# A change to a kernel

A Trainium2 kernel in raw Bass. Each change is traced through the code before it is run; then its result is given, and at the end why.

## The inputs

From the reference program:

~~~python
kernel_name = 'mk_dlrm_tower_d1_rec_r8_107fd1'
~~~

The reference program's inputs, by name, type and shape:

~~~text
dense_ctx: float32 [2048, 16]
ids: int32 [2048, 39]
tbl_0: float32 [125000, 64]
tbl_1: float32 [1250, 64]
tbl_2: float32 [1000, 64]
tbl_3: float32 [1000, 64]
tbl_4: float32 [1000, 64]
tbl_5: float32 [1000, 64]
tbl_6: float32 [1250, 64]
tbl_7: float32 [1250, 64]
tbl_8: float32 [1250, 64]
tbl_9: float32 [1000, 64]
tbl_10: float32 [1000, 64]
tbl_11: float32 [1250, 64]
tbl_12: float32 [1000, 64]
tbl_13: float32 [125000, 64]
tbl_14: float32 [12500, 64]
tbl_15: float32 [1250, 64]
tbl_16: float32 [1250, 64]
tbl_17: float32 [12500, 64]
tbl_18: float32 [125000, 64]
tbl_19: float32 [1000, 64]
tbl_20: float32 [1250, 64]
tbl_21: float32 [1000, 64]
tbl_22: float32 [12500, 64]
tbl_23: float32 [12500, 64]
tbl_24: float32 [1250, 64]
tbl_25: float32 [1250, 64]
tbl_26: float32 [1000, 64]
tbl_27: float32 [1250, 64]
tbl_28: float32 [1250, 64]
tbl_29: float32 [1250, 64]
tbl_30: float32 [1250, 64]
tbl_31: float32 [1250, 64]
tbl_32: float32 [12500, 64]
tbl_33: float32 [1250, 64]
tbl_34: float32 [1000, 64]
tbl_35: float32 [1250, 64]
tbl_36: float32 [1000, 64]
tbl_37: float32 [12500, 64]
tbl_38: float32 [12500, 64]
W_top1: float32 [144, 512]
b_top1: float32 [512]
W_top2: float32 [512, 256]
b_top2: float32 [256]
W_top3: float32 [256, 1]
L0_rec_inner_w: float32 [128, 39]
~~~

## The kernel

This version passes the check below.

~~~python
from contextlib import ExitStack
import concourse.bass as bass
import numpy as np
from concourse import mybir
F32 = mybir.dt.float32
BF16 = mybir.dt.bfloat16
F16 = mybir.dt.float16
F32R = mybir.dt.float32r
I32 = mybir.dt.int32
ALU = mybir.AluOpType
ACT = mybir.ActivationFunctionType
AX = mybir.AxisListType
P = 128
B, F, E, U = 2048, 39, 64, 128
D, H1, H2 = 16, 512, 256
TB = 128
NB = 2 * TB
STEPS = B // NB
KP = 125
PAIR_CH = [8] * 6 + [10] * 3
PAIRS = len(PAIR_CH)
N_ONEHOT = 2 * PAIRS
MAX_CH = max(PAIR_CH)
PARTS = 3
J = 3
EG = 22
PITCH = J * EG
KT = J * F
G = 4
UNITS = -(-EG // G)
SIZE = [min(G, EG - G * u) for u in range(UNITS)]
SIDES = 2
STEP_UNITS = SIDES * UNITS
ORDER = [(u, (j,)) for u in range(UNITS - 1) for j in range(J)] + [(UNITS - 1, (0, 1))]
QUADS = len(ORDER) // 2
LAST_QUAD = [max(n for n, o in enumerate(ORDER) if o[0] == u) // 2 for u in range(UNITS)]
XR = 3
XS = 3
MOVES = 3
SQ = 2
SUMS = QUADS // 2
SUM_E = E // SUMS
OHR = 3
STAGES = 4
DUP = 2
IDR = 3
JOBS = [
    ("look", (0, 0), -0.9), ("look", (0, 1), -0.5), ("look", (1, 0), 1.4), ("look", (1, 1), 1.9),
    ("mlp", 0, 3), ("look", (2, 0), 3.8), ("look", (2, 1), 4.3), ("look", (3, 0), 6), ("look", (3, 1), 6.5),
    ("mlp", 1, 7.2), ("look", (4, 0), 8.4), ("look", (4, 1), 8.9), ("mlp", 2, 10), ("look", (5, 0), 10.6),
    ("look", (5, 1), 11.1), ("mlp", 3, 11.8), ("look", (6, 0), 12.8), ("look", (6, 1), 13.3),
    ("look", (7, 0), 15), ("look", (7, 1), 15.5), ("look", (8, 0), 17.2), ("look", (8, 1), 17.7),
]
assert len(JOBS) % 2 == 0
LEAD = 5.2
START = -4
WIDE = (slice(0, 112), slice(112, KP))
HALF = EG // SIDES
PAIR_AT = [[HALF * h + HALF * n / len(ORDER) for n in range(len(ORDER))] for h in range(SIDES)]
TURN_AT = [[max(PAIR_AT[h][3 * u] - LEAD, HALF * h + 0.3 * u - 3.6) for u in range(UNITS)] for h in range(SIDES)]
TURN_LAG = 0.2
HIGH_LAG = -0.1
LOW_LAG = 0.5
STACK_LAG = 0.6
IDX_AT = 1.5
DENSE_AT = 12
DENSE_HIGH_LAG = 1.5
DENSE_LOW_LAG = 2
QUAD_AT = [[PAIR_AT[h][2 * q + 1] + 0.4 for q in range(QUADS)] for h in range(SIDES)]
SQUARE_LAG = 0.1
ADD_LAG = 0.6
JOB_LAG = 0.4
FILL_LAG = 0.6
READ_LAG = -0.2
HOT_LEAD = 2.7
HOT_AT = [at - HOT_LEAD for kind, what, at in JOBS if kind == "look" and what[1] == 0]
IDS_LAG = 0.4
IDS_AT = [HOT_AT[k - IDR] + IDS_LAG if k >= IDR else HOT_AT[k - IDR + PAIRS] - EG + IDS_LAG for k in range(PAIRS)]
def mlp_jobs(s):
    for n, (kind, part, at) in enumerate(JOBS):
        if kind == "mlp":
            yield n, max(at, EG - 0.6) if part >= 2 and isinstance(s, int) and s == STEPS - 1 else at
def last_in_ring(n, ring, slot):
    return max(m for m in range(n) if m % ring == slot)
def timetable(rows, s):
    steps = [(at + k * EG, k, name, n) for k in (-1, 0, 1) for at, name, n in rows(s + k)
             if START <= at + k * EG < START + EG]
    return [step[1:] for step in sorted(steps, key=lambda step: step[0])]
LOOKS = 2 * PAIRS
MLP_READS = [2, 4, 6, 7]
MLPS = MLP_READS[-1]
def build(nc, tables, ids, ids_by_field, dense_t, w_t, w1, b1, w2, b2, w3, out):
    with ExitStack() as ctx:
        def sb(name, shape, dt):
            return ctx.enter_context(nc.sbuf_tensor(name, shape, dt))
        def pb(name, shape, dt):
            return ctx.enter_context(nc.psum_tensor(name, shape, dt))
        def sem(name):
            return ctx.enter_context(nc.semaphore(name))
        x_all = sb("x_all", [P, 4, F * PITCH], F32)
        x = [x_all[:, k, :] for k in range(4)]
        x_slots = [t.rearrange("p (f c) -> p f c", c=PITCH) for t in x]
        stage = [x_all[0:KP, 2:4, :].rearrange("p k c -> p (k c)")[:, k * 2 * MAX_CH * E:][:, 0:2 * ch * E]
                 .rearrange("p (q c e) -> p q c e", q=2, c=ch)
                 for k, ch in [(n % STAGES, ch) for n, ch in enumerate(PAIR_CH)]]
        idx = [sb(f"idx{k}", [P, F], I32) for k in range(4)]
        idh = [sb(f"idh{k}", [KP, DUP, 2, NB], F16) for k in range(IDR)]
        onehot = [sb(f"onehot{k}", [KP, MAX_CH, 2, NB], BF16) for k in range(OHR)]
        table = [sb(f"table{k}", [KP, 2, ch, PARTS, E], BF16) for k, ch in enumerate(PAIR_CH)]
        row_no = {ch: sb(f"row_no{ch}", [KP, ch], F32) for ch in sorted(set(PAIR_CH))}
        xh = sb("xh", [KT, XR, TB * G], F32R)
        xl = sb("xl", [KT, XR, TB * G], F32R)
        xs = [sb(f"xs{k}", [3 * F, J, TB * G], F32R) for k in range(XS)]
        ws = sb("ws", [3 * F, U], F32R)
        ident = sb("ident", [P, P], F32)
        sq = [sb(f"sq{k}", [P, TB, SUM_E], F32) for k in range(SQ)]
        ids_all = sq[0][0:PAIRS * STEPS, 0:2 * NB // SUM_E, :].rearrange("p b e -> p (b e)").bitcast(I32)
        ids_low = sq[1][0:PAIRS * STEPS, 0:DUP * NB // SUM_E, :].rearrange("p b e -> p (b e)").bitcast(F16).rearrange("p (d c) -> p d c", d=DUP)
        z_part = sb("z_part", [P, TB, SUMS], F32)
        z = [sb(f"z{k}", [P, NB], F32) for k in range(2)]
        dense = sb("dense", [P, NB], F32R)
        dense_f = sb("dense_f", [P, NB], F32)
        y = [sb(f"y{k}", [1, NB], F32) for k in range(2)]
        w1z = sb("w1z", [P, H1], F32)
        w1d = sb("w1d", [P, H1], F32R)
        w2s = sb("w2s", [P, H1 // P, H2], F32)
        w3s = sb("w3s", [P, H2 // P], F32)
        b1s = sb("b1s", [P, H1 // P], F32)
        b2s = sb("b2s", [P, H2 // P], F32)
        h1 = sb("h1", [P, H1 // P, NB], F32)
        w1d_f = h1[0:D, 0:2, :].rearrange("p k c -> p (k c)")
        h2 = sb("h2", [P, H2 // P, NB], F32)
        w3t = h2[0:3 * F, 0, 0:U]
        wl3 = h2[0:3 * F, 0, U:2 * U].bitcast(F32R)
        ones = h2[:, 1, 0:P]
        delta = [pb(f"delta{k}", [P, 4 * NB], F32) for k in range(2)]
        turned = [pb(f"turned{k}", [P, TB * G], F32) for k in range(2)]
        side = [pb(f"side{k}", [P, 512], F32) for k in range(2)]
        idx_in = [sem(f"idx_in{k}") for k in range(4)]
        gathered = [sem(f"gathered{k}") for k in range(4)]
        ids_in = sem("ids_in")
        ids_cast = sem("ids_cast")
        ids_out = sem("ids_out")
        idh_in = [sem(f"idh_in{k}") for k in range(IDR)]
        tables_in = [sem(f"tables_in{k}") for k in range(PAIRS)]
        wj_in = sem("wj_in")
        mlp_in = sem("mlp_in")
        rest_in = sem("rest_in")
        stored = [sem(f"stored{k}") for k in range(2)]
        pads_zero = sem("pads_zero")
        ones_set = sem("ones_set")
        dense_zero = sem("dense_zero")
        ident_set = sem("ident_set")
        rows_set = sem("rows_set")
        part1 = sem("part1")
        rest1 = sem("rest1")
        part2 = sem("part2")
        split = sem("split")
        hot = sem("hot")
        looked = sem("looked")
        filled = sem("filled")
        turned_up = sem("turned_up")
        xh_ready = sem("xh_ready")
        xl_ready = sem("xl_ready")
        dense_in = sem("dense_in")
        w1d_high = sem("w1d_high")
        w1d_low = sem("w1d_low")
        dense_high = sem("dense_high")
        dense_low = sem("dense_low")
        stacked = [sem(f"stacked{k}") for k in range(XS)]
        w_high = sem("w_high")
        w_low = sem("w_low")
        w_ready = sem("w_ready")
        projected = sem("projected")
        squared = sem("squared")
        summed = sem("summed")
        z_ready = sem("z_ready")
        mlp_done = sem("mlp_done")
        mlp_read = sem("mlp_read")
        out_row = out.rearrange("b o -> o b")
        ids16 = nc.dram_tensor("ids16", (PAIRS * STEPS, DUP * 2 * NB), F16).ap()
        at_units = lambda s, h: s * STEP_UNITS + h * UNITS
        at_quads = lambda s, h: s * (SIDES * QUADS) + h * QUADS
        at_sums = lambda s, h: s * (SIDES * SUMS) + h * SUMS
        at_looks = lambda s: (s + 1) * LOOKS
        at_pairs = lambda s: (s + 1) * PAIRS
        at_mlps = lambda s: (s - 1) * 4
        at_reads = lambda s: (s - 1) * MLPS
        def at_stack(s, i):
            return (s * (STEP_UNITS // XS) + i // XS + 1) * (16 * MOVES)
        def before(s, i, ring):
            return (s, i - ring) if i >= ring else (s - 1, i - ring + STEP_UNITS)
        def in_range(s, first=0, last=STEPS - 1):
            return not isinstance(s, int) or first <= s <= last
        def wait(eng, semaphore, value):
            if not isinstance(value, int) or value > 0:
                eng.wait_ge(semaphore, value)
        def supersteps(eng, step, first, last):
            assert (last - first) % 2 == 1
            with eng.Fori(0, (last - first + 1) // 2) as i:
                for k in range(2):
                    step(i * 2 + (first + k), (first + k) % 2)
        with nc.Block() as block:
            @block.sync
            def _(sp):
                def load_idx(s, k):
                    sp.dma_start(idx[k][:, :], ids[bass.ds((s * 2 + k % 2) * TB, TB), :]).then_inc(idx_in[k], 16)
                def load_ids(s, k):
                    if s > 0 or k >= IDR:
                        sp.wait_ge(hot, s * PAIRS + k - IDR + 1)
                    for rows in WIDE:
                        sp.dma_start(idh[k % IDR][rows, :, :, :].rearrange("p d q b -> p (d q b)"),
                                     ids16[k * STEPS + s, :].partition_broadcast(rows.stop - rows.start)
                                     ).then_inc(idh_in[k % IDR], 16)
                def load_table(k):
                    if k >= STAGES:
                        sp.wait_ge(split, k - STAGES + 1)
                    for q in range(2):
                        for rows in WIDE:
                            sp.dma_start(stage[k][rows, q, :, :], tables[2 * k + q].rearrange("(p c) e -> p c e", c=PAIR_CH[k])[rows, :, :]).then_inc(tables_in[k], 16)
                load_idx(0, 0)
                sp.dma_start(ids_all, ids_by_field).then_inc(ids_in, 16)
                load_idx(0, 1)
                load_table(0)
                load_table(1)
                sp.wait_ge(ids_out, 16)
                load_ids(0, 0)
                load_ids(0, 1)
                load_table(2)
                load_ids(0, 2)
                load_table(3)
                sp.dma_start(w1d_f[:, :], w1[P:P + D, :]).then_inc(mlp_in, 16)
                for c in range(3):
                    sp.dma_start(w3t[c:3 * F:3, :], w_t).then_inc(wj_in, 16)
                for k in range(STAGES, PAIRS):
                    load_ids(0, k - 1)
                    load_table(k)
                load_ids(0, PAIRS - 1)
                sp.wait_ge(w_low, 1)
                sp.wait_ge(w_high, 1)
                sp.dma_start(ws[2:3 * F:3, :].bitcast(F32), wl3[2:3 * F:3, :].bitcast(F32)).then_inc(w_ready, 16)
                load_idx(1, 2)
                load_idx(1, 3)
                sp.dma_start(w1z[:, :], w1[0:P, :]).then_inc(rest_in, 16)
                sp.dma_start(w2s[:, :, :], w2.rearrange("(k p) n -> p k n", p=P)).then_inc(rest_in, 16)
                with nc.allow_non_contiguous_dma(reason="small vectors, once"):
                    sp.dma_start(w3s[:, :], w3.rearrange("(k p) o -> p (k o)", p=P)).then_inc(rest_in, 16)
                    sp.dma_start(b1s[:, :], b1.rearrange("(k p) -> p k", p=P)).then_inc(stored[0], 16)
                    sp.dma_start(b2s[:, :], b2.rearrange("(k p) -> p k", p=P)).then_inc(stored[1], 16)
                def restack(s, i):
                    then, last = before(s, i, XS)
                    if not isinstance(then, int) or then >= 0:
                        sp.wait_ge(projected, at_quads(then, last // UNITS) + LAST_QUAD[last % UNITS] + 1)
                    to = xs[i % XS]
                    size = SIZE[i % UNITS]
                    for ready, half, copies in ((xh_ready, xh, (0, 2)), (xl_ready, xl, (1,))):
                        sp.wait_ge(ready, s * STEP_UNITS + i + 1)
                        for c in copies:
                            sp.dma_start(to[c:3 * F:3, :, 0:size * TB].bitcast(F32), half[:, i % XR, 0:size * TB].bitcast(F32)).then_inc(stacked[i % XS], 16)
                def load_dense(s):
                    if s == 0:
                        sp.wait_ge(dense_zero, 2)
                    else:
                        sp.wait_ge(dense_low, s)
                    for r in range(0, P, 32):
                        sp.dma_start(dense_f[r:r + D, :], dense_t[:, s * NB:(s + 1) * NB]).then_inc(dense_in, 16)
                def load_both_idx(s):
                    p = s % 2
                    for k in (2 * p, 2 * p + 1):
                        sp.wait_ge(gathered[k], (s - p) * (8 * (F - N_ONEHOT)))
                        load_idx(s, k)
                def rows(s):
                    todo = []
                    if in_range(s):
                        todo += [(TURN_AT[h][u] + STACK_LAG, "restack", h * UNITS + u) for h in range(SIDES) for u in range(UNITS)]
                        todo += [(DENSE_AT, "load dense", 0)]
                    if in_range(s, last=STEPS - 2):
                        todo += [(IDS_AT[k], "load ids", k) for k in range(PAIRS)]
                    if in_range(s, last=STEPS - 3):
                        todo += [(IDX_AT, "load idx", 0)]
                    return todo
                for s in range(-1, STEPS):
                    for k, name, n in timetable(rows, s):
                        if name == "restack":
                            restack(s + k, n)
                        elif name == "load ids":
                            load_ids(s + k + 1, n)
                        elif name == "load dense":
                            load_dense(s + k)
                        else:
                            load_both_idx(s + k + 2)
                for k in range(2):
                    sp.wait_ge(stored[k], 16 + 16 * (STEPS // 2))
            @block.gpsimd
            def _(pool):
                def gather(s, p, first=False):
                    for k in (2 * p, 2 * p + 1):
                        if not first:
                            pool.wait_ge(turned_up, at_units(s - 2, k % 2) + UNITS)
                        pool.wait_ge(idx_in[k], 16 if first else s * 8 + (16 - 8 * p))
                        if not first:
                            pool.nop(nofuse=True)
                        for f in range(N_ONEHOT, F):
                            pool.indirect_dma_start(
                                x_slots[k][:, f, 0:E], None, tables[f],
                                bass.IndirectOffsetOnAxis(idx[k][:, f:f + 1], 0),
                            ).then_inc(gathered[k], 16)
                for ch, rows in row_no.items():
                    pool.iota(rows[:, :], [[1, ch]], base=0, channel_multiplier=ch,
                              allow_small_or_imprecise_dtypes=True).then_inc(rows_set, 1)
                pool.wait_ge(ones_set, 1)
                pool.affine_select(ident[:, :], ones[:, :], [[-1, P]], ALU.is_equal, 0.0,
                                   base=0, channel_multiplier=1).then_inc(ident_set, 1)
                gather(0, 0, first=True)
                pool.wait_ge(split, PAIRS)
                gather(1, 1, first=True)
                supersteps(pool, gather, 2, STEPS - 1)
            @block.tensor
            def _(pe):
                def free_bank(s, n):
                    known = isinstance(s, int)
                    for back in range(3):
                        for m in reversed(range(n if back == 0 else len(JOBS))):
                            kind, what = JOBS[m][:2]
                            there = not known or (s - back >= 1 if kind == "mlp" else -1 <= s - back < STEPS - 1)
                            if m % 2 == n % 2 and there:
                                if kind == "look":
                                    pe.wait_ge(filled, at_looks(s - back) + 2 * what[0] + what[1] + 1)
                                else:
                                    pe.wait_ge(mlp_read, at_reads(s - back) + MLP_READS[what])
                                return
                def look_up(s, n, k, h):
                    free_bank(s, n)
                    if h == 0:
                        pe.wait_ge(hot, at_pairs(s) + k + 1)
                    if isinstance(s, int) and s == -1 and h == 0:
                        pe.wait_ge(split, k + 1)
                    for q in range(2):
                        for c in range(PAIR_CH[k]):
                            mm = pe.matmul(side[n % 2][:, q * PARTS * E:(q + 1) * PARTS * E],
                                           onehot[k % OHR][:, c, q, h * TB:(h + 1) * TB],
                                           table[k][:, q, c, :, :].rearrange("p r e -> p (r e)"),
                                           start=c == 0, stop=c == PAIR_CH[k] - 1)
                    mm.then_inc(looked, 1)
                def mlp(s, n, part, p):
                    if part == 0:
                        pe.wait_ge(z_ready, s * SIDES)
                        pe.wait_ge(dense_low, s)
                    free_bank(s, n)
                    bank = side[n % 2]
                    if part < 2:
                        for m in range(2):
                            cols = slice((2 * part + m) * P, (2 * part + m + 1) * P)
                            o = bank[:, m * NB:(m + 1) * NB]
                            pe.matmul(o, w1z[:, cols], z[1 - p][:, :], start=True, stop=False)
                            mm = pe.matmul(o, w1d[:, cols], dense[:, :],
                                           start=False, stop=True)
                    elif part == 2:
                        for m in range(2):
                            for k in range(H1 // P):
                                if m == 0:
                                    pe.wait_ge(mlp_read, at_reads(s) + k + 1)
                                mm = pe.matmul(bank[:, m * NB:(m + 1) * NB], w2s[:, k, m * P:(m + 1) * P],
                                               h1[:, k, :], start=k == 0, stop=k == H1 // P - 1)
                    else:
                        for k in range(H2 // P):
                            pe.wait_ge(mlp_read, at_reads(s) + MLP_READS[1] + k + 1)
                            mm = pe.matmul(bank[0:1, 0:NB], w3s[:, k:k + 1], h2[:, k, :],
                                           start=k == 0, stop=k == H2 // P - 1)
                    mm.then_inc(mlp_done, 1)
                def transpose(s, h, u, p):
                    if u == 0:
                        k = 2 * p + h
                        pe.wait_ge(gathered[k], (s - p + 2) * (8 * (F - N_ONEHOT)))
                        pe.wait_ge(filled, at_looks(s) - (1 - h))
                    wait(pe, xl_ready, at_units(s, h) + u - 1)
                    rows = turned[u % 2][0:KT, 0:SIZE[u] * TB].rearrange("p (b g) -> p b g", g=SIZE[u])
                    for g in range(SIZE[u]):
                        e0 = G * u + g
                        mm = pe.transpose(rows[:, :, g], x[2 * p + h][:, e0:e0 + EG * (KT - 1) + 1:EG], ident[:, :])
                    mm.then_inc(turned_up, 1)
                def project(s, h, n):
                    u, js = ORDER[n]
                    i = h * UNITS + u
                    if js[0] == 0:
                        pe.wait_ge(stacked[i % XS], at_stack(s, i))
                    quad = n // 2
                    if n % 2 == 0:
                        wait(pe, squared, at_quads(s, h) + quad - 1)
                    size = SIZE[u]
                    bank = delta[quad % 2][:, (n % 2) * 2 * NB:(n % 2 + 1) * 2 * NB].rearrange("p (b g) -> p b g", g=G)
                    for m, j in enumerate(js):
                        mm = pe.matmul(bank[:, :, m * size:(m + 1) * size], ws[:, :],
                                       xs[i % XS][:, j, 0:size * TB].rearrange("p (b g) -> p b g", g=size), start=True, stop=True)
                    if n % 2 == 1:
                        mm.then_inc(projected, 1)
                def rows(s):
                    todo = []
                    if in_range(s):
                        for h in range(SIDES):
                            todo += [(TURN_AT[h][u] + TURN_LAG, "transpose", (h, u)) for u in range(UNITS)]
                            todo += [(PAIR_AT[h][n], "project", (h, n)) for n in range(len(ORDER))]
                    if in_range(s, last=STEPS - 2):
                        todo += [(at + JOB_LAG, "look up", n) for n, (kind, _, at) in enumerate(JOBS) if kind == "look"]
                    if in_range(s, first=1, last=STEPS):
                        todo += [(at + JOB_LAG, "mlp", n) for n, at in mlp_jobs(s)]
                    return todo
                def step(s, p):
                    for k, name, n in timetable(rows, s):
                        if name == "transpose":
                            transpose(s + k, *n, (p + k) % 2)
                        elif name == "project":
                            project(s + k, *n)
                        elif name == "look up":
                            look_up(s + k, n, *JOBS[n][1])
                        else:
                            mlp(s + k, n, JOBS[n][1], (p + k) % 2)
                pe.wait_ge(ident_set, 1)
                for n, (kind, what, _) in enumerate(JOBS):
                    if kind == "look":
                        look_up(-1, n, *what)
                pe.wait_ge(pads_zero, 2)
                pe.wait_ge(w_ready, 16)
                step(-1, 1)
                step(0, 0)
                pe.wait_ge(pads_zero, 4)
                pe.wait_ge(w1d_low, 2)
                pe.wait_ge(rest_in, 16 * 3)
                supersteps(pe, step, 1, STEPS - 2)
                step(STEPS - 1, 1)
                step(STEPS, 0)
            @block.scalar
            def _(act):
                def high_half(s, h, u):
                    act.wait_ge(turned_up, at_units(s, h) + u + 1)
                    i = h * UNITS + u
                    then, last = before(s, i, XR)
                    if not isinstance(then, int) or then >= 0:
                        act.wait_ge(stacked[last % XS], at_stack(then, last))
                    act.activation(xh[:, i % XR, 0:SIZE[u] * TB], turned[u % 2][0:KT, 0:SIZE[u] * TB], ACT.Copy).then_inc(xh_ready, 1)
                def dense_half(s):
                    act.wait_ge(dense_in, (s + 1) * (16 * P // 32))
                    if not isinstance(s, int) or s > 0:
                        act.wait_ge(mlp_done, at_mlps(s) + 2)
                    act.activation(dense[:, :], dense_f[:, :], ACT.Copy).then_inc(dense_high, 1)
                def square(s, h, quad):
                    act.wait_ge(projected, at_quads(s, h) + quad + 1)
                    part = quad // 2
                    if quad % 2 == 0:
                        wait(act, summed, at_sums(s, h) + part - (SQ - 1))
                    first = (quad % 2) * (SUM_E // 2)
                    act.activation(sq[part % SQ][:, :, first:first + SUM_E // 2].rearrange("p b (k g) -> p k b g", g=G),
                                   delta[quad % 2][:, :].rearrange("p (k b g) -> p k b g", b=TB, g=G), ACT.Square).then_inc(squared, 1)
                def read_mlp(s, n, part, p):
                    act.wait_ge(mlp_done, at_mlps(s) + part + 1)
                    bank = side[n % 2]
                    if part < 3:
                        to, bias = ((h1, b1s), (h1, b1s), (h2, b2s))[part]
                        for m in range(2):
                            k = 2 * part + m if part < 2 else m
                            act.activation(to[:, k, :], bank[:, m * NB:(m + 1) * NB], ACT.Relu,
                                           bias=bias[:, k:k + 1]).then_inc(mlp_read, 1)
                    else:
                        act.wait_ge(stored[1 - p], s * 8 + 8 * p)
                        act.activation(y[1 - p][:, :], bank[0:1, 0:NB], ACT.Copy).then_inc(mlp_read, 1)
                        act.wait_ge(mlp_read, at_reads(s) + MLPS)
                        act.dma_start(out_row[:, bass.ds((s - 1) * NB, NB)], y[1 - p][:, :]).then_inc(stored[1 - p], 16)
                def rows(s):
                    todo = []
                    if in_range(s):
                        for h in range(SIDES):
                            todo += [(TURN_AT[h][u] + HIGH_LAG, "high half", (h, u)) for u in range(UNITS)]
                            todo += [(QUAD_AT[h][q] + SQUARE_LAG, "square", (h, q)) for q in range(QUADS)]
                        todo += [(DENSE_AT + DENSE_HIGH_LAG, "dense high", 0)]
                    if in_range(s, first=1, last=STEPS):
                        todo += [(at + JOB_LAG + READ_LAG, "read mlp", n) for n, at in mlp_jobs(s)]
                    return todo
                def step(s, p):
                    for k, name, n in timetable(rows, s):
                        if name == "high half":
                            high_half(s + k, *n)
                        elif name == "square":
                            square(s + k, *n)
                        elif name == "dense high":
                            dense_half(s + k)
                        else:
                            read_mlp(s + k, n, JOBS[n][1], (p + k) % 2)
                act.wait_ge(ids_in, 16)
                act.activation(ids_low[:, 0, :], ids_all, ACT.Copy).then_inc(ids_cast, 1)
                act.wait_ge(ids_cast, 2)
                act.dma_start(ids16, ids_low.rearrange("p d c -> p (d c)")).then_inc(ids_out, 16)
                for k in range(PAIRS + 1):
                    if k < PAIRS:
                        act.wait_ge(tables_in[k], 2 * 16 * len(WIDE))
                        act.activation(table[k][:, :, :, 0, :], stage[k], ACT.Copy).then_inc(part1, 1)
                    if k:
                        act.wait_ge(rest1, k)
                        act.activation(table[k - 1][:, :, :, 1, :], stage[k - 1], ACT.Copy).then_inc(part2, 1)
                    if k == STAGES - 1:
                        act.wait_ge(wj_in, 16 * 3)
                        act.activation(ws[:, :], w3t[:, :], ACT.Copy).then_inc(w_high, 1)
                        act.wait_ge(mlp_in, 16)
                        act.wait_ge(dense_zero, 2)
                        act.activation(w1d[0:D, :], w1d_f[:, :], ACT.Copy).then_inc(w1d_high, 1)
                        act.activation(w1d[64:64 + D, :], w1d_f[:, :], ACT.Copy).then_inc(w1d_high, 1)
                act.wait_ge(w1d_low, 1)
                act.activation(w1d[96:96 + D, :], w1d[32:32 + D, :].bitcast(F32), ACT.Copy).then_inc(w1d_low, 1)
                step(-1, 1)
                step(0, 0)
                for k in range(2):
                    act.wait_ge(stored[k], 16)
                supersteps(act, step, 1, STEPS - 2)
                step(STEPS - 1, 1)
                step(STEPS, 0)
            @block.vector
            def _(dve):
                def make_hot(s, k):
                    dve.wait_ge(idh_in[k % IDR], ((s + 1) * (PAIRS // IDR) + k // IDR + 1) * (16 * len(WIDE)))
                    if k >= OHR:
                        dve.wait_ge(looked, at_looks(s) + 2 * (k - OHR) + 2)
                    elif not (isinstance(s, int) and s == -1):
                        dve.wait_ge(looked, at_looks(s - 1) + 2 * last_in_ring(PAIRS, OHR, k) + 2)
                    ch = PAIR_CH[k]
                    for c in range(0, ch, DUP):
                        ins = dve.tensor_scalar(onehot[k % OHR][:, c:c + DUP, :, :], idh[k % IDR][:, :, :, :],
                                                row_no[ch][:, c:c + 1], None, ALU.is_equal)
                    ins.then_inc(hot, 1)
                def low_half(s, h, u):
                    dve.wait_ge(xh_ready, at_units(s, h) + u + 1)
                    i = h * UNITS + u
                    dve.tensor_tensor(xl[:, i % XR, 0:SIZE[u] * TB], turned[u % 2][0:KT, 0:SIZE[u] * TB],
                                      xh[:, i % XR, 0:SIZE[u] * TB].bitcast(F32), ALU.subtract).then_inc(xl_ready, 1)
                def dense_rest(s):
                    dve.wait_ge(dense_high, s + 1)
                    dve.tensor_tensor(dense[P // 2:P, :], dense_f[P // 2:P, :], dense[P // 2:P, :].bitcast(F32),
                                      ALU.subtract).then_inc(dense_low, 1)
                def fill(s, n, k, h, p):
                    dve.wait_ge(looked, at_looks(s) + 2 * k + h + 1)
                    parts = side[n % 2][:, 0:2 * PARTS * E].rearrange("p (q r e) -> p q e r", q=2, r=PARTS)
                    dve.tensor_reduce(x_slots[2 * p + h][:, 2 * k:2 * k + 2, 0:E], parts, AX.X, ALU.add).then_inc(filled, 1)
                def add(s, h, part, p):
                    dve.wait_ge(squared, at_quads(s, h) + 2 * part + 2)
                    if part == 0:
                        wait(dve, z_ready, s * SIDES + h)
                    dve.tensor_reduce(z_part[:, :, part], sq[part % SQ][:, :, :], AX.X, ALU.add).then_inc(summed, 1)
                    if part == SUMS - 1:
                        dve.wait_ge(summed, at_sums(s, h) + SUMS)
                        dve.tensor_reduce(z[p][:, h * TB:(h + 1) * TB], z_part[:, :, :], AX.X, ALU.add).then_inc(z_ready, 1)
                def rows(s):
                    todo = []
                    if in_range(s):
                        for h in range(SIDES):
                            todo += [(TURN_AT[h][u] + LOW_LAG, "low half", (h, u)) for u in range(UNITS)]
                            todo += [(QUAD_AT[h][2 * m + 1] + ADD_LAG, "add", (h, m)) for m in range(SUMS)]
                        todo += [(DENSE_AT + DENSE_LOW_LAG, "dense low", 0)]
                    if in_range(s, last=STEPS - 2):
                        todo += [(at + FILL_LAG, "fill", n) for n, (kind, _, at) in enumerate(JOBS) if kind == "look"]
                        todo += [(HOT_AT[k], "make hot", k) for k in range(PAIRS)]
                    return todo
                def step(s, p):
                    for k, name, n in timetable(rows, s):
                        if name == "low half":
                            low_half(s + k, *n)
                        elif name == "add":
                            add(s + k, *n, (p + k) % 2)
                        elif name == "fill":
                            fill(s + k, n, *JOBS[n][1], (p + k + 1) % 2)
                        elif name == "dense low":
                            dense_rest(s + k)
                        else:
                            make_hot(s + k, n)
                dve.memset(ones[:, :], 1.0).then_inc(ones_set, 1)
                dve.wait_ge(ids_in, 16)
                dve.tensor_scalar(ids_low[:, 1, :], ids_all, 1.0, None, ALU.subtract).then_inc(ids_cast, 1)
                for t in x_slots[0:2]:
                    dve.memset(t[:, :, E:PITCH], 0.0).then_inc(pads_zero, 1)
                dve.memset(w1d[:, :].bitcast(F32), 0.0).then_inc(dense_zero, 1)
                dve.memset(dense_f[:, :], 0.0).then_inc(dense_zero, 1)
                dve.wait_ge(rows_set, len(row_no))
                make_hot(-1, 0)
                make_hot(-1, 1)
                def fill_first(pair):
                    for n, (kind, what, _) in enumerate(JOBS):
                        if kind == "look" and what[0] == pair:
                            fill(-1, n, *what, 0)
                for k in range(PAIRS + 1):
                    if k < PAIRS:
                        dve.wait_ge(part1, k + 1)
                        dve.tensor_tensor(stage[k], stage[k], table[k][:, :, :, 0, :], ALU.subtract).then_inc(rest1, 1)
                    if k:
                        dve.wait_ge(part2, k)
                        dve.tensor_tensor(table[k - 1][:, :, :, 2, :], stage[k - 1], table[k - 1][:, :, :, 1, :],
                                          ALU.subtract).then_inc(split, 1)
                    if k == PAIRS - 2:
                        dve.wait_ge(w_high, 1)
                        dve.tensor_tensor(wl3[:, :], w3t[:, :], ws[:, :].bitcast(F32), ALU.subtract).then_inc(w_low, 1)
                        dve.wait_ge(w1d_high, 2)
                        dve.tensor_tensor(w1d[32:32 + D, :], w1d_f[:, :], w1d[0:D, :].bitcast(F32), ALU.subtract).then_inc(w1d_low, 1)
                    if k >= 2:
                        fill_first(k - 2)
                        if k < PAIRS:
                            make_hot(-1, k)
                fill_first(PAIRS - 1)
                dve.wait_ge(split, PAIRS)
                for t in x_slots[2:4]:
                    dve.memset(t[:, :, E:PITCH], 0.0).then_inc(pads_zero, 1)
                step(-1, 1)
                step(0, 0)
                supersteps(dve, step, 1, STEPS - 2)
                step(STEPS - 1, 1)
                step(STEPS, 0)
def kernel(**inputs):
    import concourse.bacc as bacc
    from concourse.bass_utils import run_bass_kernel_spmd as run
    nc = bacc.Bacc("TRN2", target_bir_lowering=False, num_devices=1)
    arrays = {}
    def put(name, a):
        a = np.ascontiguousarray(a)
        arrays[name] = a
        return nc.dram_tensor(name, a.shape, mybir.dt.from_np(a.dtype), kind="ExternalInput").ap()
    small = []
    for ch in PAIR_CH:
        small += [f for f in range(F) if inputs[f"tbl_{f}"].shape[0] == KP * ch and f not in small][:2]
    slots = small + [f for f in range(F) if f not in small]
    ids = np.asarray(inputs["ids"])
    tables = [put(f"tbl_{f}", inputs[f"tbl_{f}"]) for f in slots]
    args = [
        put("ids", ids[:, slots]),
        put("ids_by_field", ids[:, small].reshape(STEPS, NB, PAIRS, 2).transpose(2, 0, 3, 1).reshape(PAIRS * STEPS, 2 * NB)),
        put("dense_t", np.asarray(inputs["dense_ctx"]).T),
        put("w_t", np.asarray(inputs["L0_rec_inner_w"])[:, slots].T),
    ]
    args += [put(n, inputs[n]) for n in ("W_top1", "b_top1", "W_top2", "b_top2", "W_top3")]
    out = nc.dram_tensor("out", (B, 1), F32, kind="ExternalOutput").ap()
    build(nc, tables, *args, out)
    r = run(nc, [arrays], core_ids=[0])
    return r.results[0]["out"]
~~~

## The check

Each version is built for the chip and then run in the instruction-level simulator with its race detector on. The run must end, and the outputs must be finite and agree with the reference within bounds. A version can fail by a data race, a semaphore race, a deadlock, NaN or inf, wrong values, a read of memory that it has not written, or a refusal by the build. The simulator fills memory that was never written with NaN and refuses most reads of bytes that still belong to an earlier tile.

## Change 1, to the kernel above

~~~diff
--- before.py
+++ after.py
@@ -74,7 +74,7 @@
 READ_LAG = -0.2
 HOT_LEAD = 2.7
 HOT_AT = [at - HOT_LEAD for kind, what, at in JOBS if kind == "look" and what[1] == 0]
-IDS_LAG = 0.4
+IDS_LAG = 1.4
 IDS_AT = [HOT_AT[k - IDR] + IDS_LAG if k >= IDR else HOT_AT[k - IDR + PAIRS] - EG + IDS_LAG for k in range(PAIRS)]
 def mlp_jobs(s):
     for n, (kind, part, at) in enumerate(JOBS):
@@ -206,8 +206,8 @@
                 def load_idx(s, k):
                     sp.dma_start(idx[k][:, :], ids[bass.ds((s * 2 + k % 2) * TB, TB), :]).then_inc(idx_in[k], 16)
                 def load_ids(s, k):
-                    if s > 0 or k >= IDR:
-                        sp.wait_ge(hot, s * PAIRS + k - IDR + 1)
+                    if k >= IDR:
+                        sp.wait_ge(hot, k - IDR + 1)
                     for rows in WIDE:
                         sp.dma_start(idh[k % IDR][rows, :, :, :].rearrange("p d q b -> p (d q b)"),
                                      ids16[k * STEPS + s, :].partition_broadcast(rows.stop - rows.start)
@@ -274,8 +274,6 @@
                     if in_range(s):
                         todo += [(TURN_AT[h][u] + STACK_LAG, "restack", h * UNITS + u) for h in range(SIDES) for u in range(UNITS)]
                         todo += [(DENSE_AT, "load dense", 0)]
-                    if in_range(s, last=STEPS - 2):
-                        todo += [(IDS_AT[k], "load ids", k) for k in range(PAIRS)]
                     if in_range(s, last=STEPS - 3):
                         todo += [(IDX_AT, "load idx", 0)]
                     return todo
@@ -283,8 +281,6 @@
                     for k, name, n in timetable(rows, s):
                         if name == "restack":
                             restack(s + k, n)
-                        elif name == "load ids":
-                            load_ids(s + k + 1, n)
                         elif name == "load dense":
                             load_dense(s + k)
                         else:
@@ -443,6 +439,12 @@
                     if not isinstance(s, int) or s > 0:
                         act.wait_ge(mlp_done, at_mlps(s) + 2)
                     act.activation(dense[:, :], dense_f[:, :], ACT.Copy).then_inc(dense_high, 1)
+                def load_ids(s, k):
+                    act.wait_ge(hot, s * PAIRS + k - IDR + 1)
+                    for rows in WIDE:
+                        act.dma_start(idh[k % IDR][rows, :, :, :].rearrange("p d q b -> p (d q b)"),
+                                      ids16[bass.ds(k * STEPS + s, 1), :].rearrange("o n -> (o n)").partition_broadcast(rows.stop - rows.start)
+                                      ).then_inc(idh_in[k % IDR], 16)
                 def square(s, h, quad):
                     act.wait_ge(projected, at_quads(s, h) + quad + 1)
                     part = quad // 2
@@ -472,6 +474,8 @@
                             todo += [(TURN_AT[h][u] + HIGH_LAG, "high half", (h, u)) for u in range(UNITS)]
                             todo += [(QUAD_AT[h][q] + SQUARE_LAG, "square", (h, q)) for q in range(QUADS)]
                         todo += [(DENSE_AT + DENSE_HIGH_LAG, "dense high", 0)]
+                    if in_range(s, last=STEPS - 2):
+                        todo += [(IDS_AT[k], "load ids", k) for k in range(PAIRS)]
                     if in_range(s, first=1, last=STEPS):
                         todo += [(at + JOB_LAG + READ_LAG, "read mlp", n) for n, at in mlp_jobs(s)]
                     return todo
@@ -483,6 +487,8 @@
                             square(s + k, *n)
                         elif name == "dense high":
                             dense_half(s + k)
+                        elif name == "load ids":
+                            load_ids(s + k + 1, n)
                         else:
                             read_mlp(s + k, n, JOBS[n][1], (p + k) % 2)
                 act.wait_ge(ids_in, 16)
@@ -509,7 +515,9 @@
                 step(0, 0)
                 for k in range(2):
                     act.wait_ge(stored[k], 16)
-                supersteps(act, step, 1, STEPS - 2)
+                supersteps(act, step, 1, STEPS - 4)
+                step(STEPS - 3, 1)
+                step(STEPS - 2, 0)
                 step(STEPS - 1, 1)
                 step(STEPS, 0)
             @block.vector
~~~

### Trace

1. The hunks in order.
- `IDS_LAG` 0.4 to 1.4: shifts every `IDS_AT`.
- Sync `load_ids`: the `hot` wait loses `s`; it now serves only the prologue.
- Sync `rows` and its loop: the "load ids" rows and branch go, with their `hot` waits.
- New ScalarE `load_ids`: waits `hot`, reads `ids16` through `bass.ds`, writes `idh[k % IDR]`, increments `idh_in` by 16 twice.
- ScalarE `rows` and `step`: "load ids" rows for `last=STEPS - 2`, calling `load_ids(s + k + 1, n)`.
- ScalarE `supersteps` ends at `STEPS - 4`; steps 5 and 6 are unrolled.

2. Sync prologue. All remaining calls are `load_ids(0, k)`. With s=0 the old value was `k - IDR + 1` for k≥3, equal to the new one.

3. Times. `HOT_AT` = −3.6, −1.3, 1.1, 3.3, 5.7, 7.9, 10.1, 12.3, 14.5. New `IDS_AT`: k=0,1,2 give −10.5, −8.3, −6.1; k=3..8 give −2.2, 0.1, 2.5, 4.7, 7.1, 9.3. The window is [−4, 18), so k=0..2 of `rows(s+1)` fall in step s at 11.5, 13.7, 15.9, and k=3..8 of `rows(s)` fall in step s.

4. Coverage. Does each r in 0..6 load `load_ids(r+1, k)` exactly once? Step −1 takes k=0..2 of r=0. Step 0 takes k=3..8 of r=0 and k=0..2 of r=1. The loop is `Fori(0, 2)` over steps 1–4, and (4−1)%2==1 meets the assert. Step 4 takes k=0..2 of r=5. Step 5 takes k=3..8 of r=5 and k=0..2 of r=6. Step 6 takes k=3..8 of r=6, and `in_range(7, last=6)` drops r=7. Step 7 takes none. With the old bound, symbolic step 6 would have loaded r=7; the unrolling removes that. One extra set exists: `in_range(s, last=STEPS - 2)` has first=0, so r=−1 is out and the prologue is not repeated. The highest row is 8·8+7=71 of 72, in bounds.

5. Parity and other ScalarE rows. `step(5, 1)` and `step(6, 0)` match s%2. In int steps 5 and 6, `rows(4..7)` are in range for high half, square, dense and mlp. `mlp_jobs(7)` is not the special case in step 6 for any row inside the window: the times 3..11.8 plus 22 exceed 18, and the moved time 21.4+0.2+22 does too. For `rows(s−1)`, the mlp times minus 22 fall below −4. The sequence is the same as the loop gave.

6. Counts on `idh_in`. `make_hot(s, k)` waits `((s+1)*3 + k//3 + 1)*32`. For make_hot(0,0) this is 128: slot 0 has prologue loads k=0,3,6 (96) plus load_ids(1,0) (32). Can an early load fill the count? The next load on slot 0, load_ids(1,3), waits `hot` ≥ 9+3−3+1=10. The prologue makes 9, and make_hot(0,0) is the tenth. So no later increment arrives before the wait is passed. Last trip: make_hot(6,8) waits (21+2+1)·32=768, which is 24 loads on slot 2: 8 steps × 3.

7. Overwrite of `idh`. load_ids(1,0) waits `hot` ≥ 7, which is make_hot(−1,6), the last reader of slot 0. `hot` is attached to the last `tensor_scalar` of that group, as before. The previous write to the slot, sync's load_ids(0,6), was waited on by make_hot(−1,6) at 96, so the sync DMA and the ScalarE DMA are ordered through `hot`. load_ids(7,8) waits 63+6=69, make_hot(6,5), slot 2: the right reader.

8. Read of `ids16` from ScalarE. The store is `act.dma_start(ids16, ...).then_inc(ids_out, 16)`, and ScalarE never waits on `ids_out`. The Trainium skill, DMA: Bandwidth & Descriptors, says that two DMAs on one queue are not ordered, so the issue order does not help. Is there a chain? Sync waits `ids_out` 16, then issues load_ids(0,0); DVE waits `idh_in[0]` for it in make_hot(−1,0), and later increments `hot`; ScalarE waits `hot` ≥ 7. The store has completed before the first new read.

9. Deadlock: the `hot` wait now blocks ScalarE. load(k) waits on make_hot(k−3), which sits on DVE at 1.4 earlier. Does any DVE instruction up to that make_hot need ScalarE work placed after the load?
`TURN_AT[0]` = −3.6, −3.3, −1.075, 0.99, 3.05, 5.11, and side 1 adds 11. High half is at −0.1 and low half at +0.5, so a low half ahead of make_hot has its high half ahead of the load. An add at QUAD+0.6 needs a square at QUAD+0.1, also earlier.
make_hot(j) waits `looked` for pair j−3, second half: for j=3 (3.3), look (0,1) on PE at −0.1. A fill at at+0.6 needs its look at at+0.4 on PE, and every earlier PE instruction.

10. PE instructions that need ScalarE or sync work later than their own time. `project` waits `squared` two quads back, earlier. It waits `stacked`: restack at TURN+0.6, with the project at least 3.0 later. Restack waits `projected` for unit i−3. For u=3 (restack 1.59), unit 0's last quad is q=1, project n=3 at 2.06; u=3's project is at 6.19. High half u waits `stacked` of u−3, whose restack waits `projected` of u−6. All of this predates the change. `free_bank` waits `mlp_read`, with reads at at+0.2 against mlp at at+0.4: read 0 at 3.2 precedes look (2,1) at 4.7. mlp 2 at 10.4 needs reads at 3.2 and 7.4. Every PE need on ScalarE lies earlier in time.

11. The reverse hazard: ScalarE waits on PE work later than its own time, with a load behind it. Read mlp at T+0.2 waits on PE at T+0.4. High half at T−0.1 waits on a transpose at T+0.2, and that transpose waits on low half u−2. Could PE up to T+0.4 need a make_hot that needs a load behind the blocked ScalarE instruction? make_hot(k) follows load(k) by at least 5: k=3 has load −2.2 and hot 3.3; k=0 has load 11.5 and hot 18.4. PE needs `hot` 3.1 later still. A cycle would need a forward dependency of over 5 units. High half u=1 of side 1 at 7.6 waits on restack of unit 4 (3.65), which is backward. Transpose of side 1, u=1 at 7.9 waits on low half of unit 5 (5.61), also backward. No cycle forms.

12. Prologue to step −1. ScalarE's first load at 11.5 waits `hot` ≥ 7. DVE's prologue needs `part1`, `part2`, `w_high` and `w1d_high`, all ahead on ScalarE. ScalarE's `w1d_low` wait is met at DVE k=7, after make_hot(−1,6). Sync's load_ids(0,8) waits `hot` 6. All these are met without ScalarE step work.

13. Removed sync waits. Did `hot` order anything else on sync? `restack`, `load_dense` and `load_both_idx` carry their own waits. The first restack writes `xs`, which aliases nothing. `load_both_idx(2)` waits `gathered` ≥ 2·8·21=336, all 21 gathers. `load_dense(0)` waits `dense_zero`. None relied on `hot`.

14. Legality. ScalarE DMA is HWDGE per the same DMA page of the Trainium skill; F16 to F16 is no cast. A register-offset DRAM slice on ScalarE already appears in `out_row[:, bass.ds(...)]`. New are the broadcast of a dynamic row and up to 36 dynamic DMAs in the loop body. On register limits for these the Trainium skill does not say, and the builder's code is not printed. The shape is 1024 elements per partition on both sides.

15. Weighing. Counts, coverage, ordering and the wait graph all close. The riskiest new access is the ScalarE read of `ids16` and the write of `idh`, closed by `act.wait_ge(hot, s * PAIRS + k - IDR + 1)`. A build refusal over dynamic DMA offsets remains possible but is not shown by printed lines. The forecast is a pass.

Verdict before the run: it passes the check (chance of passing: 75 in 100).

### Result

The version passed the check. It also gave the right result on a Trainium2 chip.

## Why change 1 passed

A near version failed with a semaphore race:

~~~text
SemaphoreRace: The program ends on core 0 but no engine of the core is ordered after these semaphore increments. Wait for each on core 0 before the program ends (a plain Pool drain also waits for Pool's own DMAs):
  semaphore $111 idh_in0: Activation (I-4331) (incremented it to 784), Activation (I-4332) (incremented it to 800)
  semaphore $112 idh_in1: Activation (I-4380) (incremented it to 784), Activation (I-4381) (incremented it to 800)
  semaphore $113 idh_in2: Activation (I-4401) (incremented it to 784), Activation (I-4402) (incremented it to 800)
~~~

From that version to this one:

~~~diff
--- before.py
+++ after.py
@@ -516,5 +516,7 @@
                 for k in range(2):
                     act.wait_ge(stored[k], 16)
-                supersteps(act, step, 1, STEPS - 2)
+                supersteps(act, step, 1, STEPS - 4)
+                step(STEPS - 3, 1)
+                step(STEPS - 2, 0)
                 step(STEPS - 1, 1)
                 step(STEPS, 0)
~~~

The change moves the "load ids" rows onto ScalarE, whose steps run inside `supersteps` with a symbolic s. The code's `in_range` returns true for any non-int s, so `last=STEPS - 2` does not filter inside the loop. Loop step s reads `rows(s+1)` for k=0..2 (times 11.5, 13.7, 15.9). A loop ending at step 6 therefore takes r=7 and issues `load_ids(8, 0..2)`, a set that no `make_hot` consumes. Sync never met this: its `for s in range(-1, STEPS)` uses ints.

`supersteps(act, step, 1, STEPS - 4)` with int `step(STEPS - 3, 1)` and `step(STEPS - 2, 0)` closes it: `in_range(7, last=6)` drops those rows. Step 5 is unrolled only to keep the loop's step count even, as the assert requires.

The near version kept `STEPS - 2`. The highest waits on each `idh_in` slot are (21+2+1)·32=768. One extra load of two DMAs per slot gives 784 and 800, the values in the message for idh_in0..2 (I-4331/I-4332, I-4380/I-4381, I-4401/I-4402). The deciding rule comes from the message: every increment by a DMA must be ordered before some engine by program end. The near version on a chip: not run.

The trace in hindsight. The forecast was right. Step 4 decided it: it saw that symbolic step 6 would load r=7 and that the unrolling drops it; step 6's 768 matches the message's 784 and 800.

Step 9: "DVE at 1.4 earlier" holds for every k, but the `TURN_AT[0]` entry −3.3 in that step is false: for u=1 the code gives max(2.0625 − 5.2, −3.3) = −3.14. Step 10: "project at least 3.0 later" holds: unit 0 has restack at −3.0 and project at 0, exactly 3.0, the least of all units; its "last quad is q=1, project n=3 at 2.06" holds.

Step 11: "follows load(k) by at least 5" holds (minimum 5.2). Its times 7.6 and 7.9 for side 1, u=1 carry over the false −3.3; they are 7.76 and 8.06. Both waits still point backward, so no conclusion changes.

Step 14 rested on unprinted builder code; the build and chip run settle the dynamic-DMA doubt.

To carry over. When timetable rows move from an engine with int steps to one whose steps run in a hardware loop, check which range guards stop filtering on a symbolic index. Count each semaphore's final increments against its highest wait.
